# A change to a kernel

A Trainium2 kernel in raw Bass. Each change is traced through the code before it is run; then its result is given, and at the end why.

## The inputs

From the reference program:

~~~python
kernel_name = 'mk_adaln_d1_jaxref_r8_2db6c0'
_drawn_inputs = setup_inputs
def setup_inputs(seed: int=0):
    np.random.seed(seed)
    _w = jnp.asarray
    def _L0_attn_setup():
        import jax, jax.numpy as jnp
        import numpy as np
        BH = 32
        BW = 32
        key = jax.random.key(seed)
        k1, k2, k3, k4 = jax.random.split(key, 4)
        B, S, K, N = (2, 256, 512, 512)
        data = jax.random.normal(k1, (B, S, K), dtype=jnp.float32)
        weight = jax.random.normal(k2, (N, K), dtype=jnp.float32) * 0.02
        bias = jax.random.normal(k3, (N,), dtype=jnp.float32) * 0.02
        Nb, Kb = (N // BH, K // BW)
        block_on = jax.random.uniform(k4, (Nb, Kb)) < 0.3
        mask = jnp.repeat(jnp.repeat(block_on, BH, axis=0), BW, axis=1).astype(jnp.int32)
        return {'data': data, 'mask': mask, 'weight': weight, 'bias': bias}
    _L0_attn_in = _L0_attn_setup()
    def _L0_ffn_setup():
        import jax, jax.numpy as jnp
        import numpy as np
        DIM = 512
        HID = 1376
        R = 16
        SCALING = 32.0 / 16.0
        def _lora_linear(x, w, a, b):
            base = jnp.einsum('bsd,od->bso', x, w)
            low = jnp.einsum('bsr,or->bso', jnp.einsum('bsd,rd->bsr', x, a), b)
            return base + low * SCALING
        key = jax.random.key(seed)
        ks = jax.random.split(key, 10)
        s_in = 1.0 / np.sqrt(DIM)
        s_hid = 1.0 / np.sqrt(HID)
        return {'x': jax.random.normal(ks[0], (4, 256, DIM), jnp.float32), 'w1': jax.random.normal(ks[1], (HID, DIM), jnp.float32) * s_in, 'w3': jax.random.normal(ks[2], (HID, DIM), jnp.float32) * s_in, 'w2': jax.random.normal(ks[3], (DIM, HID), jnp.float32) * s_hid, 'lora_A1': jax.random.normal(ks[4], (R, DIM), jnp.float32) * s_in, 'lora_B1': jax.random.normal(ks[5], (HID, R), jnp.float32) * 0.02, 'lora_A3': jax.random.normal(ks[6], (R, DIM), jnp.float32) * s_in, 'lora_B3': jax.random.normal(ks[7], (HID, R), jnp.float32) * 0.02, 'lora_A2': jax.random.normal(ks[8], (R, HID), jnp.float32) * s_hid, 'lora_B2': jax.random.normal(ks[9], (DIM, R), jnp.float32) * 0.02}
    _L0_ffn_in = _L0_ffn_setup()
    _L0_c = _w((lambda *s: np.random.randn(*s).astype(np.float32) * 0.05)(2, 512))
    _L0_wmod = _w((lambda *s: np.random.randn(*s).astype(np.float32) * 0.05)(512, 6 * 512) * 512 ** (-0.5))
    _d = {'L0_attn_data': _L0_attn_in['data'], 'L0_attn_mask': _L0_attn_in['mask'], 'L0_attn_weight': _L0_attn_in['weight'], 'L0_attn_bias': _L0_attn_in['bias'], 'L0_ffn_w1': _L0_ffn_in['w1'], 'L0_ffn_w3': _L0_ffn_in['w3'], 'L0_ffn_w2': _L0_ffn_in['w2'], 'L0_ffn_lora_A1': _L0_ffn_in['lora_A1'], 'L0_ffn_lora_B1': _L0_ffn_in['lora_B1'], 'L0_ffn_lora_A3': _L0_ffn_in['lora_A3'], 'L0_ffn_lora_B3': _L0_ffn_in['lora_B3'], 'L0_ffn_lora_A2': _L0_ffn_in['lora_A2'], 'L0_ffn_lora_B2': _L0_ffn_in['lora_B2'], 'L0_c': _L0_c, 'L0_wmod': _L0_wmod}
    _x0 = _d['L0_attn_data']
    _d['L0_attn_data'] = jax.random.normal(jax.random.fold_in(jax.random.key(seed), 1), (2, 512, 512), dtype=_x0.dtype)
    del _x0
    return _d
def setup_inputs(seed=0):
    import zlib
    import numpy as np
    out = dict(_drawn_inputs(seed))
    spreads = {}
    factors = {'L0_attn_bias': 8.0}
    for name, (base, spread) in spreads.items():
        noise = np.random.default_rng([zlib.crc32(name.encode()), seed]).standard_normal(out[name].shape)
        drawn = base * np.exp(spread * noise) if base else spread * noise
        out[name] = jnp.asarray(drawn.astype(out[name].dtype))
    for name, factor in factors.items():
        out[name] = (out[name] * factor).astype(out[name].dtype)
    return out
~~~

## The kernel

This version passes the check below. Parts that the changes do not touch are left out, as marked.

~~~python
from contextlib import ExitStack
import numpy as np
import concourse.bass as bass
from concourse import mybir
P = 128
ALU = mybir.AluOpType
ACT = mybir.ActivationFunctionType
AX = mybir.AxisListType
F32 = mybir.dt.float32
F32R = mybir.dt.float32r
I32 = mybir.dt.int32
B, S, D, HID, R = 2, 512, 512, 1376, 16
BLOCK = 32
SCALING = 32.0 / 16.0
EPS = 1e-05
GATE_MIN = 0.25
KT = D // P
T = S // P
TILES = B * T
NORMS = 2 * TILES
HT = -(-HID // P)
WIDTH = [min(P, HID - j * P) for j in range(HT)]
NB = D // BLOCK
HALF = D // 2
SLOTS = 4
WARM_MATMULS = 12
RANKS = 4 * R
QUAD = 32
SHIFT_A, SCALE_A, GATE_A, SHIFT_F, SCALE_F, GATE_F = range(6)
# ... lines 30 to 33 left out
LORA_COLS = LORA_A2 + A2_COLS
LORA_CUTS = [(LORA_B13, LORA_B13 + 2 * P), (LORA_A13, LORA_A2 + P), (LORA_B13 + 2 * P, LORA_A13),
             (LORA_B2, LORA_B13), (LORA_A2 + P, LORA_COLS)]
LORA_A = (1, 4)
LORA_LATE = (2, 4)
def lora_start(n):
    return sum(hi - lo for i, (lo, hi) in enumerate(LORA_CUTS[0:n]) if (i in LORA_LATE) == (n in LORA_LATE))
LORA_RAW = lora_start(3) + 2 * D
ROWS = 6
SELECT, UV_SELECT = 0, KT
KEEP_B = UV_SELECT + P
KEEP_A, KEEP_UV, HALF_ON = KEEP_B + 1, KEEP_B + 2, KEEP_B + 3
CONST_COLS = HALF_ON + 2
ALL_ROWS = B * ROWS
TILE_ROWS = (T - 1) * QUAD + ALL_ROWS
ORDER = (2, 3, 0, 1)
NORM_A, NORM_F = (0, 2), (1, 3)
X1_POOL = (0, 1)
WHOLE_DVE = (0, 1)
X2_POOL = (0, 1, 2, T, T + 2)
STEP_TURN = {5: 0, 6: 1, 7: 2, 8: 3}
def piece_mid(s):
    return (1, 2) if s == 2 else None
def piece_late(s):
    return (0, 2) if s == 1 else (s, 2) if 2 <= s < HT else None
def pieces_up(s):
    return [(s + 1, 0), (s + 1, 1)] if s + 1 < HT else []
PIECES = [(0, 0), (0, 1)]
for step in range(HT):
    PIECES += pieces_up(step) + [p for p in (piece_mid(step), piece_late(step)) if p]
PIECE = {p: r for r, p in enumerate(PIECES)}
FIRST_MERGES = 2
def side_jobs():
    jobs = []
    for s in range(HT):
        jobs += [("merge", PIECE[p]) for p in pieces_up(s) + [piece_mid(s), piece_late(s)] if p]
        if s == 0:
            jobs.append(("gate", 1))
        if s in STEP_TURN:
            jobs.append(("turn", STEP_TURN[s]))
    return jobs
SIDE_JOBS = side_jobs()
SIDE = {job: n for n, job in enumerate(SIDE_JOBS)}
def build(nc, x, x_cols, mask, weight, bias, ffn, lora, c, wmod_ca, wmod_sa, wmod, identity, consts, out):
# ... lines 78 to 80 left out
    with ExitStack() as ctx:
        def sb(name, shape, dt=F32, at=ctx):
            return at.enter_context(nc.sbuf_tensor(name, shape, dt))
        def sem(name):
            return ctx.enter_context(nc.semaphore(name))
        xt = sb("xt", [P, B, T, D])
        ht_hi = [sb(f"ht_hi{b}", [P, KT, S], F32R) for b in range(B)]
        ht_lo = [sb(f"ht_lo{b}", [P, KT, S], F32R) for b in range(B)]
# ... lines 89 to 99 left out
        stats = sb("stats", [P, 4, 2, 6])
        total = sb("total", [P, T])
        moments = sb("moments", [P, 4, T, 2])
        rstd = sb("rstd", [P, 4, T])
        exponent = sb("exponent", [P, T])
        centre = sb("centre", [P, 2])
        half_on = sb("half_on", [P, 2])
        def weight_tiles(js, at):
            for j in js:
                up_hi.append(sb(f"w13_hi{j}", [P, KT, 2, WIDTH[j]], F32R, at))
                up_lo.append(sb(f"w13_lo{j}", [P, KT, 2, WIDTH[j]], F32R, at))
                down_hi.append(sb(f"w2_hi{j}", [P, D], F32R, at))
                down_lo.append(sb(f"w2_lo{j}", [P, D], F32R, at))
        up_hi, up_lo, down_hi, down_lo = [], [], [], []
        weight_tiles(range(1), ctx)
        with ExitStack() as early:
# ... lines 116 to 133 left out
            block_ones = sb("block_ones", [P, P], at=early)
            hbuf = sb("hbuf", [P, 2, S], at=early)
            const = sb("const", [P, CONST_COLS], at=early)
            lora_raw = sb("lora_raw", [P, LORA_RAW], at=early)
# ... lines 138 to 144 left out
        acc = [ctx.enter_context(nc.psum_tensor(f"acc{t}", [P, D], F32)) for t in range(T)]
        up_a = ctx.enter_context(nc.psum_tensor("up_a", [P, S], F32))
        up_b = ctx.enter_context(nc.psum_tensor("up_b", [P, S], F32))
        side = [ctx.enter_context(nc.psum_tensor(f"side{n}", [P, 512], F32)) for n in range(2)]
# ... lines 149 to 152 left out
        const_loaded = sem("const_loaded")
        ident_loaded = sem("ident_loaded")
        bias_loaded = sem("bias_loaded")
        x_loaded = [[sem(f"x_loaded{b}_{t}") for t in range(T)] for b in range(B)]
        xc_loaded = [[sem(f"xc_loaded{b}_{k}") for k in range(KT)] for b in range(B)]
        mask_loaded = [sem(f"mask_loaded{k}") for k in range(KT)]
# ... lines 159 to 172 left out
        half_on_ready = sem("half_on_ready")
# ... lines 174 to 214 left out
        gate_row_loaded = [[sem(f"gate_row_loaded{n}_{b}") for b in range(B)] for n in range(2)]
        summed = sem("summed")
        stats_ready = [sem(f"stats_ready{i}") for i in range(4)]
        moments_ready = [sem(f"moments_ready{i}") for i in range(4)]
        exponent_ready = sem("exponent_ready")
        variance_ready = [sem(f"variance_ready{i}") for i in range(4)]
# ... lines 221 to 250 left out
        def f32(ap):
            return ap.bitcast(F32)
        def x_high_done(b, k):
            if b == 0:
                return (x_high_ready[0], k) if k else (x_first_ready, 1)
            return x_high_ready[1], k + 1
        def norm_values(b):
            tiles = norm_cols[:].rearrange("p (t c) -> p t c", t=T)
            return tiles[:, :, b * ROWS:(b + 1) * ROWS]
        def x_chunk(b, k):
            return (work, raw)[b][:, k]
        def scale_col(b, k):
            return uv_cols[:, k, 2 * b:2 * b + 1]
        def weight_parts(r):
            j, n = PIECES[r]
            if n < 2:
                half = slice(n * KT // 2, (n + 1) * KT // 2)
                src = raw[:, r % SLOTS, 0:KT * WIDTH[j]].rearrange("p (k m n) -> p k m n", k=KT // 2, m=2)
                return src, up_hi[j][:, half], up_lo[j][:, half]
            return raw[0:WIDTH[j], r % SLOTS], down_hi[j][0:WIDTH[j]], down_lo[j][0:WIDTH[j]]
        def lora_place(n):
            start, (lo, hi) = lora_start(n), LORA_CUTS[n]
            place = ca_sb[:].rearrange("p q k n -> p (q k n)") if n in LORA_LATE else lora_raw
            return place[:, start:start + hi - lo]
        def turn_bank(q):
            return (up_a, up_b, side[0], side[1])[q]
        def merge_bank(r):
            return (up_b, up_a)[r] if r < FIRST_MERGES else side[SIDE[("merge", r)] % 2]
        def h_done(q):
            by_dve = sum(n in WHOLE_DVE for n in range(q + 1))
            return (h_by_dve, by_dve) if q in WHOLE_DVE else (h_by_act, q + 1 - by_dve)
        def x1_done(i):
            by_pool = sum(m in X1_POOL for m in range(i + 1))
            return (x1_by_pool, by_pool) if i in X1_POOL else (x1_by_dve, i + 1 - by_pool)
        def x2_done(n):
            by_pool = sum(m in X2_POOL for m in range(n + 1))
            return (x2_by_pool, by_pool) if n in X2_POOL else (x2_by_dve, n + 1 - by_pool)
        def gate_bank(n):
            return side[SIDE[("gate", 1)] % 2] if n else up_b
        def moments_bank(b):
            return side[0] if b else up_b
        def load_gates(queue, n, b):
            dst = gate_row if n else gate_row_a[b]
            for q in range(KT):
                row = q * QUAD + b
                queue.dma_start(dst[:, q * P:(q + 1) * P],
                                (gates_a, gates_f)[n][row:row + 1].unsqueeze(1).broadcast_to([1, P, P])
                                ).then_inc(gate_row_loaded[n][b], 16)
        block = ctx.enter_context(nc.Block())
        @block.sync
        def _(sp):
            def load_x(b):
                for t in range(T):
                    sp.dma_start(xt[:, b, t], x_rows[b, :, t]).then_inc(x_loaded[b][t], 16)
            def load_x_chunk(b, k):
                sp.dma_start(x_chunk(b, k), x_cols[b, :, k]).then_inc(xc_loaded[b][k], 16)
            def load_lora(n):
                lo, hi = LORA_CUTS[n]
                if n in LORA_LATE:
                    sp.wait_ge(ca_out, KT)
                sp.dma_start(lora_place(n), lora[:, lo:hi]).then_inc(lora_loaded[n], 16)
            def load_mod(lo, hi, loaded):
                sp.dma_start(wmod_sb[:, :, (lo - GATE_A) * D:(hi - GATE_A) * D], wmod_rows[:, :, lo * D:hi * D]
                             ).then_inc(loaded, 16)
            for k in range(KT):
                sp.dma_start(mask_sb[:, k], mask[:, k]).then_inc(mask_loaded[k], 16)
                sp.dma_start(ca_sb[:, k], wmod_ca[:, k]).then_inc(ca_loaded[k], 16)
                sp.dma_start(wa[:, k], weight[:, k]).then_inc(wa_loaded[k], 16)
                load_x_chunk(0, k)
            load_x(0)
            load_x_chunk(1, 0)
            sp.dma_start(sa_sb[:], wmod_sa).then_inc(sa_loaded, 16)
            for k in range(1, KT):
                load_x_chunk(1, k)
            load_mod(GATE_A, SHIFT_F, wmod_ga_loaded)
            load_lora(0)
            load_lora(1)
            load_x(1)
            load_mod(SHIFT_F, GATE_F, wmod_f_loaded)
            for r in range(3 * HT):
                if r == 2:
                    load_lora(2)
                    load_lora(3)
                    load_mod(GATE_F, GATE_F + 1, wmod_gf_loaded)
                elif r == 4:
                    sp.wait_ge(gates_ready, 1)
                    load_gates(sp, 0, 1)
                    load_lora(4)
                if r >= SLOTS:
                    sp.wait_ge(w_ready, r - SLOTS + 1)
                else:
                    sp.wait_ge(x_low_ready[1], r + 1)
                sp.dma_start(raw[:, r % SLOTS], ffn[r]).then_inc(raw_loaded[r % SLOTS], 16)
            for b in range(B):
                sp.wait_ge(*((down_gated, T) if b else (gates_ready, 2)))
                load_gates(sp, 1, b)
            for n in range(TILES):
                sp.wait_ge(*x2_done(n))
                sp.dma_start(out_rows[n // T, :, n % T], xt[:, n // T, n % T]).then_inc(stored, 16)
            sp.wait_ge(stored, 16 * TILES)
        @block.gpsimd
        def _(pool):
            nc.gpsimd.memset(silu_c[:], 0.0).then_inc(silu_c_cleared, 1)
            nc.gpsimd.memset(bias_sb[:], 0.0).then_inc(bias_cleared, 1)
            nc.gpsimd.memset(uv_cols[:], 0.0).then_inc(uv_cols_cleared, 1)
            nc.gpsimd.memset(f32(norm_cols[:]), 0.0).then_inc(norm_cols_cleared, 1)
            nc.gpsimd.memset(exponent[:], -0.5).then_inc(exponent_ready, 1)
            def root(i, at):
                n, count = at.stop, at.stop - at.start
                if i == NORM_A[1]:
                    pool.wait_ge(moments_ready[i], T + 1)
                    nc.gpsimd.tensor_scalar(rstd[:, i, at], moments[:, i, at, 1], 1.0 / D, EPS, ALU.mult, ALU.add
                                            ).then_inc(variance_ready[i], count)
                else:
                    pool.wait_ge(moments_ready[i], n)
                    nc.gpsimd.tensor_scalar(rstd[:, i, at], moments[:, i, at, 1], EPS, None, ALU.add
                                            ).then_inc(variance_ready[i], count)
                pool.wait_ge(variance_ready[i], n)
                nc.gpsimd.tensor_tensor(rstd[:, i, at], rstd[:, i, at], exponent[:, 0:count], ALU.pow
                                        ).then_inc(rstd_ready[i], count)
            def x_low(k):
                pool.wait_ge(x_high_ready[1], k + 1)
                nc.gpsimd.tensor_tensor(ht_lo[1][:, k], x_chunk(1, k), f32(ht_hi[1][:, k]), ALU.subtract
                                        ).then_inc(x_low_ready[1], 1)
            def low(t):
                pool.wait_ge(high_ready, KT + t + 1)
                src = work[:, t].rearrange("p (k s) -> p k s", k=KT)
                tile = (slice(None), slice(None), slice(t * P, (t + 1) * P))
                nc.gpsimd.tensor_tensor(ht_lo[1][tile], src, f32(ht_hi[1][tile]), ALU.subtract
                                        ).then_inc(low_by_pool, 1)
            def spread(j):
                w = WIDTH[j]
                pool.wait_ge(parts_ready, 1 if j < 2 else 3)
                pool.wait_ge(half_on_ready, 1)
                if j:
                    pool.wait_ge(merge_out, PIECE[j - 1, 1] + 1)
                for n in range(2):
                    nc.gpsimd.tensor_scalar(b13[:, n, 0:w],
                                            f32(parts[:, LORA_B13 + j * P:LORA_B13 + j * P + w]),
                                            half_on[:, n:n + 1], None, ALU.mult).then_inc(b13_ready, 1)
            def add_x1(i):
                pool.wait_ge(attn_gated, i + 1)
                t = ORDER[i]
                nc.gpsimd.tensor_tensor(xt[:, 0, t], mid[t], xt[:, 0, t], ALU.add).then_inc(x1_by_pool, 1)
            def add_x2(n):
                b, t = divmod(n, T)
                pool.wait_ge(down_gated, n + 1)
                nc.gpsimd.tensor_tensor(xt[:, b, t], work[:, t], xt[:, b, t], ALU.add).then_inc(x2_by_pool, 1)
            pool.wait_ge(exponent_ready, 1)
            x_low(0)
            root(NORM_A[0], slice(0, T))
            for k in range(1, KT):
                x_low(k)
            for i in X1_POOL:
                add_x1(i)
            spread(0)
            root(NORM_A[1], slice(0, T))
            root(NORM_F[0], slice(0, 2))
            root(NORM_F[0], slice(2, T))
            spread(1)
            spread(2)
            spread(3)
            spread(4)
            spread(5)
            root(NORM_F[1], slice(0, 2))
            spread(6)
            root(NORM_F[1], slice(2, T))
            spread(7)
            low(0)
            spread(8)
            low(1)
            spread(9)
            low(2)
            spread(10)
            low(3)
            for n in range(TILES):
                if n in X2_POOL:
                    add_x2(n)
        @block.scalar
        def _(act):
            act.dma_start(ct[:], c).then_inc(c_loaded, 16)
            act.wait_ge(c_loaded, 16)
            act.wait_ge(silu_c_cleared, 1)
            nc.scalar.activation(silu_c[:, :, 0:B], ct[:, 0:KT], ACT.Silu).then_inc(silu_c_ready, 1)
            act.dma_start(ident[:], identity).then_inc(ident_loaded, 16)
            act.wait_ge(bias_cleared, 1)
            for b in range(B):
                act.dma_start(bias_sb[2 * b + 1:2 * b + 2], bias).then_inc(bias_loaded, 16)
            def ca_evacuate(k):
                act.wait_ge(ca_out, k + 1)
                if k:
                    act.wait_ge(ca_cols_out, k)
                nc.scalar.activation(mod_rows[:, 0:P], up_b[:, 0:P], ACT.Copy).then_inc(ca_rows_ready, 1)
            def sa_evacuate():
                act.wait_ge(sa_out, 1)
                act.wait_ge(ca_cols_out, KT)
                nc.scalar.activation(mod_rows[:, 0:P], up_b[:, 0:P], ACT.Copy).then_inc(sa_rows_ready, 1)
            def mod_evacuate():
                act.wait_ge(mod_out, 1)
                act.wait_ge(gates_ready, 1)
                nc.scalar.activation(mod_rows[:], up_b[:, 0:HALF], ACT.Copy).then_inc(mod_rows_ready, 1)
            def x_high(b, k):
                act.wait_ge(xc_loaded[b][k], 16)
                nc.scalar.activation(ht_hi[b][:, k], x_chunk(b, k), ACT.Copy).then_inc(x_high_ready[b], 1)
            def masked_weight_high(b, k):
                act.wait_ge(wa_masked, k + 1)
                act.wait_ge(ca_ready, k + 1)
                nc.scalar.activation(wa_hi[b][:, k], wa[:, k], ACT.Identity, scale=scale_col(b, k)
                                     ).then_inc(wa_high_ready[b], 1)
            def sums():
                i = NORM_A[1]
                for t in range(T):
                    act.wait_ge(x_loaded[1][t], 16)
                    if t >= 2:
                        act.wait_ge(summed, t - 1)
                    nc.scalar.activation(hbuf[:, t % 2], xt[:, 1, t], ACT.Copy, accum_out=total[:, t:t + 1]
                                         ).then_inc(summed, 1)
                act.wait_ge(summed, T)
                nc.scalar.activation(total[:], total[:], ACT.Copy, scale=-1.0 / D).then_inc(summed, 1)
                act.wait_ge(summed, T + 1)
                nc.scalar.activation(moments[:, i, :, 0], total[:], ACT.Copy, scale=-1.0).then_inc(moments_ready[i], 1)
                for t in range(T):
                    if t >= 2:
                        act.wait_ge(moments_ready[i], t)
                    nc.scalar.activation(hbuf[:, t % 2], xt[:, 1, t], ACT.Square, bias=total[:, t:t + 1],
                                         accum_out=moments[:, i, t, 1:2]).then_inc(moments_ready[i], 1)
            def norm_rows_evacuate(b):
                act.wait_ge(norm_rows_out, b + 1)
                if b:
                    act.wait_ge(attn_out, T)
                nc.scalar.activation(norm_rows[0:TILE_ROWS], moments_bank(b)[0:TILE_ROWS], ACT.Copy
                                     ).then_inc(norm_rows_ready, 1)
            def uv_high():
                act.wait_ge(uv_selected, 1)
                nc.scalar.activation(uv_parts[:], up_a[:], ACT.Copy).then_inc(uv_high_ready, 1)
            def gate_abs(n):
                act.wait_ge(gate_out, n + 1)
                act.wait_ge(*((cols_out, 1) if n else (sa_cols_out, 1)))
                nc.scalar.activation(mod_rows[:, 0:P], gate_bank(n)[:, 0:P], ACT.Abs, scale=2.0
                                     ).then_inc(gate_abs_ready, 1)
            def high(q):
                act.wait_ge(turned, q + 1)
                act.wait_ge(cols_ready, 1)
                act.wait_ge(attn_out, T)
                nc.scalar.activation(ht_hi[0][:, q], turn_bank(q)[:], ACT.Identity, bias=shift[:, q, 0:1],
                                     scale=one_plus[:, q, 0:1]).then_inc(high_ready, 1)
            def whole(q):
                act.wait_ge(high_ready, q + 1)
                act.wait_ge(low_by_dve, q - 1)
                nc.scalar.activation(hbuf[:, q % 2], turn_bank(q)[:], ACT.Identity, bias=shift[:, q, 0:1],
                                     scale=one_plus[:, q, 0:1]).then_inc(h_by_act, 1)
            def modulate_tile(t):
                act.wait_ge(turned, KT + t + 1)
                act.wait_ge(cols_ready, 1)
                src = side[SIDE[("turn", t)] % 2]
                for k in range(KT):
                    last = nc.scalar.activation(
                        work[:, t, k * P:(k + 1) * P], src[:, k * P:(k + 1) * P], ACT.Identity,
                        bias=shift[:, k, 1:2], scale=one_plus[:, k, 1:2])
                last.then_inc(h_by_act, 1)
                act.wait_ge(*h_done(KT + t))
                act.wait_ge(attn_out, TILES)
                nc.scalar.activation(ht_hi[1][:, :, t * P:(t + 1) * P], work[:, t].rearrange("p (k s) -> p k s", k=KT),
                                     ACT.Copy).then_inc(high_ready, 1)
            def norm(i):
                act.wait_ge(centre_ready, i + 1)
                nc.scalar.activation(work[:, ORDER[i]], xt[:, 0, ORDER[i]], ACT.Identity, bias=centre[:, i:i + 1],
                                     scale=rstd[:, NORM_F[0], i:i + 1]).then_inc(normed_by_act, 1)
            def weight_high(r):
                act.wait_ge(merged, r + 1)
                src, dst, _ = weight_parts(r)
                nc.scalar.activation(dst, src, ACT.Copy).then_inc(w_high_ready, 1)
            def lora_high(n):
                lo, hi = LORA_CUTS[n]
                act.wait_ge(lora_loaded[n], 16)
                nc.scalar.activation(parts[:, lo:hi], lora_place(n), ACT.Copy).then_inc(parts_high_ready, 1)
            ca_evacuate(0)
            act.dma_start(const[:], consts).then_inc(const_loaded, 16)
            masked_weight_high(0, 0)
            for k in range(1, KT):
                ca_evacuate(k)
                x_high(0, k)
                masked_weight_high(0, k)
                masked_weight_high(1, k - 1)
            masked_weight_high(1, 3)
            x_high(1, 0)
            sa_evacuate()
            x_high(1, 1)
            x_high(1, 2)
            x_high(1, 3)
            gate_abs(0)
            lora_high(0)
            norm_rows_evacuate(0)
            uv_high()
            lora_high(1)
            act.wait_ge(gate_spread, 1)
            nc.scalar.activation(gate_row_a[0], up_b[:], ACT.Copy).then_inc(gate_copied, 1)
            sums()
            mod_evacuate()
            weight_high(0)
            norm_rows_evacuate(1)
            norm(0)
            norm(1)
            weight_high(1)
            for q in range(KT):
                high(q)
            for q in range(KT):
                if q not in WHOLE_DVE:
                    whole(q)
            lora_high(2)
            for s in range(B * HT):
                w = WIDTH[s % HT]
                act.wait_ge(h1_out, s + 1)
                if s:
                    act.wait_ge(g_low_ready, s)
                nc.scalar.activation(g[0:w], up_a[0:w], ACT.Silu).then_inc(silu_ready, 1)
                for at in pieces_up(s):
                    weight_high(PIECE[at])
                if piece_mid(s):
                    weight_high(PIECE[piece_mid(s)])
                act.wait_ge(g_ready, s + 1)
                nc.scalar.activation(g_hi[s % 2][0:w], g[0:w], ACT.Copy).then_inc(g_high_ready, 1)
                if piece_late(s):
                    weight_high(PIECE[piece_late(s)])
                if s == 0:
                    gate_abs(1)
                    lora_high(3)
                elif s == 1:
                    lora_high(4)
                if s in STEP_TURN:
                    modulate_tile(STEP_TURN[s])
        @block.vector
        def _(dve):
            nc.vector.memset(f32(g_hi[0][:]), 1.0).then_inc(warm_ready, 1)
            nc.vector.memset(block_ones[:], 0.0).then_inc(blocks_cleared, 1)
            dve.wait_ge(blocks_cleared, 1)
            for n in range(P // BLOCK):
                at = slice(n * BLOCK, (n + 1) * BLOCK)
                nc.vector.memset(block_ones[at, at], 1.0).then_inc(blocks_ready, 1)
            def moment(i, n, src):
                if n >= 2:
                    dve.wait_ge(moments_ready[i], n - 1)
                nc.vector.bn_stats(stats[:, i, n % 2], src).then_inc(stats_ready[i], 1)
                dve.wait_ge(stats_ready[i], n + 1)
                nc.vector.bn_aggr(moments[:, i, n], stats[:, i, n % 2]).then_inc(moments_ready[i], 1)
            def moment_a(b, t):
                dve.wait_ge(x_loaded[b][t], 16)
                moment(NORM_A[b], t, xt[:, b, t])
            def norm(b, n, t):
                i = NORM_F[b]
                dve.wait_ge(rstd_ready[i], n + 1)
                nc.vector.tensor_scalar(work[:, t], xt[:, b, t], moments[:, i, n, 0:1], rstd[:, i, n:n + 1],
                                        ALU.subtract, ALU.mult).then_inc(normed, 1)
            def centres():
                dve.wait_ge(rstd_ready[NORM_F[0]], 2)
                nc.vector.scalar_tensor_tensor(centre[:], moments[:, NORM_F[0], 0:2, 0], -1.0, rstd[:, NORM_F[0], 0:2],
                                               ALU.mult, ALU.mult).then_inc(centre_ready, 2)
            def norm_parts(b):
                i = NORM_A[b]
                dve.wait_ge(rstd_ready[i], T)
                dve.wait_ge(norm_cols_cleared, 1)
                variance = moments[:, i, :, 1]
                if b:
                    nc.vector.tensor_scalar(variance, variance, 1.0 / D, None, ALU.mult).then_inc(sums_scaled, 1)
                    dve.wait_ge(sums_scaled, 1)
                nc.vector.scalar_tensor_tensor(variance, variance, EPS, rstd[:, i], ALU.add, ALU.mult
                                               ).then_inc(deviation_ready, 1)
                dve.wait_ge(deviation_ready, b + 1)
                if b:
                    dve.wait_ge(norm_rows_out, 1)
                    nc.vector.memset(f32(norm_values(0)), 0.0).then_inc(norm_first_cleared, 1)
                cols = norm_values(b).rearrange("p t (v c) -> p t v c", v=2)
                nc.vector.tensor_copy(cols[:, :, :, 0:2], moments[:, NORM_A[b]].unsqueeze(3).broadcast_to([P, T, 2, 2])
                                      ).then_inc(norm_high_ready, 1)
                dve.wait_ge(norm_high_ready, b + 1)
                nc.vector.tensor_tensor(cols[:, :, :, 2], moments[:, NORM_A[b]], f32(cols[:, :, :, 0]), ALU.subtract
                                        ).then_inc(norm_cols_ready, 1)
            def low(q):
                dve.wait_ge(high_ready, q + 1)
                dve.wait_ge(*h_done(q))
                nc.vector.tensor_tensor(ht_lo[0][:, q], hbuf[:, q % 2], f32(ht_hi[0][:, q]), ALU.subtract
                                        ).then_inc(low_by_dve, 1)
            def whole(q):
                dve.wait_ge(high_ready, q + 1)
                nc.vector.tensor_scalar(hbuf[:, q % 2], turn_bank(q)[:], one_plus[:, q, 0:1], shift[:, q, 0:1],
                                        ALU.mult, ALU.add).then_inc(h_by_dve, 1)
            def x_low(k):
                dve.wait_ge(*x_high_done(0, k))
                nc.vector.tensor_tensor(ht_lo[0][:, k], x_chunk(0, k), f32(ht_hi[0][:, k]), ALU.subtract
                                        ).then_inc(x_low_ready[0], 1)
            def x_first():
                dve.wait_ge(xc_loaded[0][0], 16)
                nc.vector.tensor_copy(ht_hi[0][:, 0], x_chunk(0, 0)).then_inc(x_first_ready, 1)
            def columns_ca(k):
                dve.wait_ge(uv_cols_cleared, 1)
                dve.wait_ge(ca_cols_out, k + 1)
                scales = uv_cols[:, k, 0:2 * B].rearrange("p (b v) -> p b v", v=2)[:, :, 0]
                nc.vector.tensor_scalar(scales, acc[2][:, k * B:(k + 1) * B], 1.0, None, ALU.add).then_inc(ca_ready, 1)
            def columns_sa():
                dve.wait_ge(sa_cols_out, 1)
                shifts = uv_cols[:, :, 0:2 * B].rearrange("p k (b v) -> p k b v", v=2)[:, :, :, 1]
                nc.vector.tensor_copy(shifts, up_b[:, P:2 * P].rearrange("p (k r) -> p k r", k=KT)[:, :, 0:B]
                                      ).then_inc(sa_ready, 1)
            def columns_f():
                dve.wait_ge(cols_out, 1)
                src = up_b[:, 0:HALF].rearrange("p (c v h b) -> p v h c b", c=2, v=2, h=2)
                nc.vector.tensor_copy(shift[:].rearrange("p (h c) b -> p h c b", h=2), src[:, 0, :, :, 0:B])
                nc.vector.tensor_scalar(one_plus[:].rearrange("p (h c) b -> p h c b", h=2), src[:, 1, :, :, 0:B],
                                        1.0, None, ALU.add).then_inc(cols_ready, 1)
            def mask_sum(k):
                dve.wait_ge(mask_loaded[k], 16)
                nc.vector.tensor_reduce(mask_part[:, k * NB:(k + 1) * NB],
                                        mask_sb[:, k].rearrange("p (n c) -> p n c", c=BLOCK),
                                        AX.X, ALU.add).then_inc(mask_summed, 1)
# ... lines 665 to 674 left out
            def masked_weight_low(b, k):
                dve.wait_ge(wa_high_ready[b], k + 1)
                nc.vector.scalar_tensor_tensor(wa_lo[b][:, k], wa[:, k], scale_col(b, k), f32(wa_hi[b][:, k]),
                                               ALU.mult, ALU.subtract).then_inc(wa_low_ready[b], 1)
            def uv_sum():
                dve.wait_ge(uv_out, 1)
                dve.wait_ge(bias_loaded, 16 * B)
                nc.vector.tensor_tensor(uv_rows[:], up_a[:], bias_sb[:], ALU.add).then_inc(uv_rows_ready, 1)
            def uv_split():
                dve.wait_ge(uv_high_ready, 1)
                dve.wait_ge(const_loaded, 16)
                nc.vector.scalar_tensor_tensor(uv_parts[:], f32(uv_parts[:]), const[:, KEEP_UV:KEEP_UV + 1],
                                               up_a[:], ALU.mult, ALU.add).then_inc(uv_ready, 1)
            def gates_of(n):
                dst = (gates_a, gates_f)[n]
                dve.wait_ge(gate_abs_ready, n + 1)
                nc.vector.tensor_scalar(dst[:], gate_bank(n)[:, 0:P], 0.0, -0.5, ALU.is_ge, ALU.add
                                        ).then_inc(gate_sign_ready, 1)
                dve.wait_ge(gate_sign_ready, n + 1)
                nc.vector.scalar_tensor_tensor(dst[:], mod_rows[:, 0:P], 2 * GATE_MIN, dst[:], ALU.max, ALU.mult
                                               ).then_inc(gates_ready, 1)
            def lora_part(n):
                lo, hi = LORA_CUTS[n]
                keep = KEEP_A if n in LORA_A else KEEP_B
                dve.wait_ge(parts_high_ready, n + 1)
                dve.wait_ge(const_loaded, 16)
                nc.vector.scalar_tensor_tensor(parts[:, lo:hi], f32(parts[:, lo:hi]), const[:, keep:keep + 1],
                                               lora_place(n), ALU.mult, ALU.add).then_inc(parts_ready, 1)
            def attn_gate(b, i):
                t = ORDER[i]
                dve.wait_ge(attn_out, b * T + i + 1)
                dve.wait_ge(rstd_ready[NORM_A[b]], T)
                if b:
                    dve.wait_ge(gate_row_loaded[0][b], 16 * KT)
                    dve.wait_ge(*x1_done(i))
                else:
                    dve.wait_ge(gate_copied, 1)
                nc.vector.scalar_tensor_tensor(mid[b * T + t], attn[b][t][:], rstd[:, NORM_A[b], t:t + 1], gate_row_a[b],
                                               ALU.mult, ALU.mult).then_inc(attn_gated, 1)
            def add_x1(b, i):
                t = ORDER[i]
                dve.wait_ge(attn_gated, b * T + i + 1)
                nc.vector.tensor_tensor(xt[:, b, t], mid[b * T + t], xt[:, b, t], ALU.add).then_inc(x1_by_dve, 1)
            def merge(r):
                src, _, _ = weight_parts(r)
                j, n = PIECES[r]
                rows = WIDTH[j] if n == 2 else P
                cols = D if n == 2 else KT * WIDTH[j]
                dve.wait_ge(raw_loaded[r % SLOTS], 16 * (r // SLOTS + 1))
                dve.wait_ge(merge_out, r + 1)
                w = raw[0:rows, r % SLOTS, 0:cols]
                nc.vector.scalar_tensor_tensor(w, merge_bank(r)[0:rows, 0:cols], SCALING, w,
                                               ALU.mult, ALU.add).then_inc(merged, 1)
            def weight_low(r):
                src, high, low_part = weight_parts(r)
                dve.wait_ge(w_high_ready, r + 1)
                nc.vector.tensor_tensor(low_part, src, f32(high), ALU.subtract).then_inc(w_ready, 1)
            def down_end(n):
                b, t = divmod(n, T)
                dve.wait_ge(down_out, n + 1)
                dve.wait_ge(gate_row_loaded[1][b], 16 * KT)
                if b:
                    dve.wait_ge(*x2_done(n - T))
                nc.vector.tensor_tensor(work[:, t], acc[t][:], gate_row[:], ALU.mult).then_inc(down_gated, 1)
                if n in X2_POOL:
                    return
                dve.wait_ge(down_gated, n + 1)
                nc.vector.tensor_tensor(xt[:, b, t], work[:, t], xt[:, b, t], ALU.add).then_inc(x2_by_dve, 1)
            mask_sum(0)
            mask_weight(0)
            columns_ca(0)
            x_first()
            x_low(0)
            mask_sum(1)
            masked_weight_low(0, 0)
            for k in range(1, KT):
                mask_weight(k)
                columns_ca(k)
                x_low(k)
                if k + 1 < KT:
                    mask_sum(k + 1)
                masked_weight_low(0, k)
            masked_weight_low(1, 0)
            for t in range(T):
                moment_a(0, t)
            masked_weight_low(1, 1)
            norm_parts(0)
            columns_sa()
            masked_weight_low(1, 2)
            uv_sum()
            gates_of(0)
            masked_weight_low(1, 3)
            lora_part(0)
            nc.vector.tensor_copy(half_on[:], const[:, HALF_ON:HALF_ON + 2]).then_inc(half_on_ready, 1)
            uv_split()
            lora_part(1)
            for i in range(T):
                attn_gate(0, i)
            for i in range(T):
                if i not in X1_POOL:
                    add_x1(0, i)
            for i in range(T):
                dve.wait_ge(*x1_done(i))
                moment(NORM_F[0], i, xt[:, 0, ORDER[i]])
                if i == 2:
                    columns_f()
            centres()
            norm_parts(1)
            merge(0)
            merge(1)
            norm(0, 2, ORDER[2])
            norm(0, 3, ORDER[3])
            weight_low(0)
            weight_low(1)
            attn_gate(1, 0)
            for q in range(KT):
                if q in WHOLE_DVE:
                    whole(q)
                low(q)
            for i in range(1, T):
                attn_gate(1, i)
            lora_part(2)
            for s in range(B * HT):
                w = WIDTH[s % HT]
                if s == 5:
                    for t in range(2, T):
                        norm(1, t, t)
                for at in pieces_up(s):
                    merge(PIECE[at])
                if s == 1:
                    lora_part(3)
                for at in pieces_up(s):
                    weight_low(PIECE[at])
                if s == 2:
                    lora_part(4)
                if piece_mid(s):
                    merge(PIECE[piece_mid(s)])
                    weight_low(PIECE[piece_mid(s)])
                dve.wait_ge(silu_ready, s + 1)
                dve.wait_ge(h3_out, s + 1)
                nc.vector.tensor_tensor(g[0:w], up_b[0:w], g[0:w], ALU.mult).then_inc(g_ready, 1)
                if piece_late(s):
                    merge(PIECE[piece_late(s)])
                dve.wait_ge(g_high_ready, s + 1)
                nc.vector.tensor_tensor(g_lo[s % 2][0:w], g[0:w], f32(g_hi[s % 2][0:w]),
                                        ALU.subtract).then_inc(g_low_ready, 1)
                if piece_late(s):
                    weight_low(PIECE[piece_late(s)])
                if s == 0:
                    gates_of(1)
                elif s == 2:
                    for i in range(T):
                        add_x1(1, i)
                elif s in (3, 4):
                    for t in (2 * s - 6, 2 * s - 5):
                        dve.wait_ge(x1_by_dve, T - len(X1_POOL) + ORDER.index(t) + 1)
                        moment(NORM_F[1], t, xt[:, 1, t])
                    if s == 4:
                        for t in range(2):
                            norm(1, t, t)
                if s == HT:
                    for n in range(T):
                        down_end(n)
            for n in range(T, TILES):
                down_end(n)
        @block.tensor
        def _(pe):
            def free_side(job):
                n = SIDE[job]
                if n < 2:
                    pe.wait_ge(*h_done(2 + n))
                else:
                    kind, index = SIDE_JOBS[n - 2]
                    if kind == "gate":
                        pe.wait_ge(gates_ready, 2)
                    elif kind == "turn":
                        pe.wait_ge(*h_done(KT + index))
                    else:
                        pe.wait_ge(merged, index + 1)
                return side[n % 2]
            def turn(q):
                pe.wait_ge(normed, 2)
                pe.wait_ge(normed_by_act, 2)
# ... lines 858 to 865 left out
            def turn_tile(t):
                dst = free_side(("turn", t))
                pe.wait_ge(normed, 2 + t + 1)
                for k in range(KT):
                    last = nc.tensor.transpose(dst[:, k * P:(k + 1) * P], work[:, t, k * P:(k + 1) * P], ident[:])
                last.then_inc(turned, 1)
            def rows_ca(k):
                pe.wait_ge(ca_loaded[k], 16)
                if k:
                    pe.wait_ge(ca_rows_ready, k)
                for i in range(KT):
                    last = nc.tensor.matmul(up_b[i * QUAD:(i + 1) * QUAD, 0:P], silu_c[:, i], ca_sb[:, k, i],
                                            start=True, stop=True)
                last.then_inc(ca_out, 1)
            def columns_ca(k):
                pe.wait_ge(ca_rows_ready, k + 1)
                if k:
                    pe.wait_ge(ca_ready, k)
                nc.tensor.matmul(acc[2][:, k * B:(k + 1) * B], mod_rows[:, 0:P], ct[:, KT], start=True, stop=True
                                 ).then_inc(ca_cols_out, 1)
            def rows_sa():
                pe.wait_ge(sa_loaded, 16)
                pe.wait_ge(ca_rows_ready, KT)
                for k in range(KT):
                    for q in range(KT):
                        last = nc.tensor.matmul(up_b[q * QUAD:(q + 1) * QUAD, 0:P], silu_c[:, k],
                                                sa_sb[:, k, q * P:(q + 1) * P], start=(k == 0), stop=(k == KT - 1))
                last.then_inc(sa_out, 1)
            def columns_sa():
                pe.wait_ge(sa_rows_ready, 1)
                pe.wait_ge(ident_loaded, 16)
                nc.tensor.transpose(up_b[:, P:2 * P], mod_rows[:, 0:P], ident[:]).then_inc(sa_cols_out, 1)
            def uv():
                pe.wait_ge(sa_ready, 1)
                pe.wait_ge(block_on_ready, KT)
                pe.wait_ge(wa_masked, KT)
                for k in range(KT):
                    last = nc.tensor.matmul(up_a[k * QUAD:(k + 1) * QUAD], uv_cols[:, k], wa[:, k],
                                            start=True, stop=True)
                last.then_inc(uv_out, 1)
            def uv_select():
                pe.wait_ge(uv_rows_ready, 1)
                pe.wait_ge(const_loaded, 16)
                nc.tensor.matmul(up_a[:], const[:, UV_SELECT:UV_SELECT + P], uv_rows[:],
                                 start=True, stop=True).then_inc(uv_selected, 1)
            def turn_moments(b):
                pe.wait_ge(norm_cols_ready, b + 1)
                pe.wait_ge(*((attn_gated, T) if b else (gates_ready, 1)))
                dst = moments_bank(b)
                for t in range(T):
                    last = nc.tensor.transpose(dst[0:TILE_ROWS, t * P:(t + 1) * P],
                                               f32(norm_cols[:, t * P:t * P + TILE_ROWS]), ident[:])
                last.then_inc(norm_rows_out, 1)
            def mod_rows_f():
                pe.wait_ge(wmod_f_loaded, 16)
                pe.wait_ge(gate_copied, 1)
                for k in range(KT):
                    for q in range(4):
                        at = ((SHIFT_F, SCALE_F)[q // 2] - GATE_A) * D + q % 2 * HALF
                        last = nc.tensor.matmul(up_b[q * QUAD:(q + 1) * QUAD, 0:HALF], silu_c[:, k],
                                                wmod_sb[:, k, at:at + HALF], start=(k == 0), stop=(k == KT - 1))
                last.then_inc(mod_out, 1)
            def columns_f():
                pe.wait_ge(mod_rows_ready, 1)
                for c in range(2):
                    last = nc.tensor.transpose(up_b[:, c * P:(c + 1) * P], mod_rows[:, c * P:(c + 1) * P], ident[:])
                last.then_inc(cols_out, 1)
# ... lines 933 to 946 left out
            def spread_gate():
                pe.wait_ge(gates_ready, 1)
                pe.wait_ge(norm_rows_ready, 1)
                for q in range(KT):
                    last = nc.tensor.matmul(up_b[:, q * P:(q + 1) * P],
                                            const[:, SELECT + q:SELECT + q + 1].broadcast_to([P, P]),
                                            gates_a[:], start=True, stop=True)
                last.then_inc(gate_spread, 1)
            def mask_blocks(k):
                blocks = slice(k * NB, (k + 1) * NB)
                pe.wait_ge(mask_summed, k + 1)
                if k:
                    pe.wait_ge(block_on_ready, k)
                nc.tensor.matmul(up_a[:, blocks], block_ones[:], mask_part[:, blocks],
                                 start=True, stop=True).then_inc(mask_out, 1)
            def attend(b, k, m, tiles):
# ... lines 963 to 970 left out
                for t in tiles:
                    if b and k == 0 and m == 0 and t in ORDER[0:2]:
                        pe.wait_ge(attn_gated, ORDER.index(t) + 1)
                    nc.tensor.matmul(attn[b][t][:], h[b][:, k, t * P:(t + 1) * P], w[b][:, k],
                                     start=(k == 0 and m == 0), stop=False)
            def attend_end(b):
                pe.wait_ge(norm_rows_ready, b + 1)
                pe.wait_ge(uv_ready, 1)
                for t in ORDER:
                    rows = slice(t * QUAD, t * QUAD + ALL_ROWS)
                    nc.tensor.matmul(attn[b][t][:], norm_rows[rows, t * P:(t + 1) * P], uv_parts[rows],
                                     start=False, stop=True).then_inc(attn_out, 1)
            def merge(r):
                j, n = PIECES[r]
                w = WIDTH[j]
                if r == 0:
                    pe.wait_ge(cols_ready, 1)
                elif r == 1:
                    pe.wait_ge(uv_ready, 1)
                else:
                    free_side(("merge", r))
                dst = merge_bank(r)
                if n < 2:
                    pe.wait_ge(b13_ready, 2 * (j + 1))
                    for k in range(KT // 2):
                        at = LORA_A13 + (n * KT // 2 + k) * P
                        last = nc.tensor.matmul(dst[:, k * 2 * w:(k + 1) * 2 * w], parts[:, at:at + P],
                                                b13[:, :, 0:w], start=True, stop=True)
                else:
                    pe.wait_ge(parts_ready, 4 if j < 2 else len(LORA_CUTS))
                    at, b2 = LORA_A2 + (j // 2) * P, LORA_B2 + j % 2 * D
                    last = nc.tensor.matmul(dst[0:w], parts[:, at:at + w], parts[:, b2:b2 + D], start=True, stop=True)
                last.then_inc(merge_out, 1)
# ... lines 1004 to 1015 left out
            def up_rest(s, n, dst, signal):
                b, j = divmod(s, HT)
                w = WIDTH[j]
                for k in range(KT):
                    if s == 0:
                        pe.wait_ge(low_by_dve, k + 1)
                    last = nc.tensor.matmul(dst[0:w], up_hi[j][:, k, n], ht_lo[b][:, k],
                                            start=False, stop=(k == KT - 1))
                last.then_inc(signal, 1)
            def up(s, n, dst, signal):
                up_high(s, n, dst)
                up_rest(s, n, dst, signal)
# ... lines 1028 to 1040 left out
            def warm(count):
                for _ in range(count):
                    nc.tensor.matmul(acc[3][:], g_hi[0][:, 0:P], g_hi[0][:], start=True, stop=True)
# ... lines 1044 to 1135 left out
def launch_inputs(x, mask, weight, bias, w1, w3, w2, a1, b1, a3, b3, a2, b2, c, wmod):
    def by_feature(m):
        return m.reshape(KT, P, -1).transpose(1, 0, 2)
# ... lines 1139 to 1144 left out
    def stack(rows):
        return np.tile(rows, (RANKS // R, 1))
# ... lines 1147 to 1173 left out
    return {
# ... lines 1175 to 1177 left out
        "weight": by_feature(weight.T),
        "bias": bias.reshape(1, D),
        "ffn": ffn,
        "lora": lora,
# ... lines 1182 to 1188 left out
def kernel(L0_attn_data, L0_attn_mask, L0_attn_weight, L0_attn_bias, L0_ffn_w1, L0_ffn_w3, L0_ffn_w2,
# ... lines 1190 to 1198 left out
    for name, a in launch_inputs(*(np.asarray(g) for g in given)).items():
        a = np.ascontiguousarray(a)
        arrays[f"in_{name}"] = a
        args[name] = nc.dram_tensor(f"in_{name}", a.shape, mybir.dt.from_np(a.dtype), kind="ExternalInput").ap()
    out = nc.dram_tensor("out", (B, S, D), F32, kind="ExternalOutput").ap()
# ... lines 1204 to 1206 left out
~~~

## The check

Each version is built for the chip and then run in the instruction-level simulator with its race detector on. The run must end, and the outputs must be finite and agree with the reference within bounds. A version can fail by a data race, a semaphore race, a deadlock, NaN or inf, wrong values, a read of memory that it has not written, or a refusal by the build. The simulator fills memory that was never written with NaN and refuses most reads of bytes that still belong to an earlier tile.

## Change 1, to the kernel above

~~~diff
--- before.py
+++ after.py
@@ -323,9 +323,9 @@
             for k in range(1, KT):
                 load_x_chunk(1, k)
             load_mod(GATE_A, SHIFT_F, wmod_ga_loaded)
+            load_x(1)
             load_lora(0)
             load_lora(1)
-            load_x(1)
             load_mod(SHIFT_F, GATE_F, wmod_f_loaded)
             for r in range(3 * HT):
                 if r == 2:
@@ -457,23 +457,24 @@
                 act.wait_ge(ca_ready, k + 1)
                 nc.scalar.activation(wa_hi[b][:, k], wa[:, k], ACT.Identity, scale=scale_col(b, k)
                                      ).then_inc(wa_high_ready[b], 1)
-            def sums():
+            def row_sum(t):
+                act.wait_ge(x_loaded[1][t], 16)
+                if t >= 2:
+                    act.wait_ge(summed, t - 1)
+                nc.scalar.activation(hbuf[:, t % 2], xt[:, 1, t], ACT.Copy, accum_out=total[:, t:t + 1]
+                                     ).then_inc(summed, 1)
+            def means():
                 i = NORM_A[1]
-                for t in range(T):
-                    act.wait_ge(x_loaded[1][t], 16)
-                    if t >= 2:
-                        act.wait_ge(summed, t - 1)
-                    nc.scalar.activation(hbuf[:, t % 2], xt[:, 1, t], ACT.Copy, accum_out=total[:, t:t + 1]
-                                         ).then_inc(summed, 1)
                 act.wait_ge(summed, T)
                 nc.scalar.activation(total[:], total[:], ACT.Copy, scale=-1.0 / D).then_inc(summed, 1)
                 act.wait_ge(summed, T + 1)
                 nc.scalar.activation(moments[:, i, :, 0], total[:], ACT.Copy, scale=-1.0).then_inc(moments_ready[i], 1)
-                for t in range(T):
-                    if t >= 2:
-                        act.wait_ge(moments_ready[i], t)
-                    nc.scalar.activation(hbuf[:, t % 2], xt[:, 1, t], ACT.Square, bias=total[:, t:t + 1],
-                                         accum_out=moments[:, i, t, 1:2]).then_inc(moments_ready[i], 1)
+            def square_sum(t):
+                i = NORM_A[1]
+                if t >= 2:
+                    act.wait_ge(moments_ready[i], t)
+                nc.scalar.activation(hbuf[:, t % 2], xt[:, 1, t], ACT.Square, bias=total[:, t:t + 1],
+                                     accum_out=moments[:, i, t, 1:2]).then_inc(moments_ready[i], 1)
             def norm_rows_evacuate(b):
                 act.wait_ge(norm_rows_out, b + 1)
                 if b:
@@ -539,13 +540,19 @@
             x_high(1, 2)
             x_high(1, 3)
             gate_abs(0)
-            lora_high(0)
+            row_sum(0)
+            row_sum(1)
             norm_rows_evacuate(0)
             uv_high()
-            lora_high(1)
+            row_sum(2)
             act.wait_ge(gate_spread, 1)
             nc.scalar.activation(gate_row_a[0], up_b[:], ACT.Copy).then_inc(gate_copied, 1)
-            sums()
+            row_sum(3)
+            means()
+            lora_high(0)
+            lora_high(1)
+            for t in range(T):
+                square_sum(t)
             mod_evacuate()
             weight_high(0)
             norm_rows_evacuate(1)
@@ -764,18 +771,19 @@
             uv_sum()
             gates_of(0)
             masked_weight_low(1, 3)
-            lora_part(0)
             nc.vector.tensor_copy(half_on[:], const[:, HALF_ON:HALF_ON + 2]).then_inc(half_on_ready, 1)
             uv_split()
-            lora_part(1)
             for i in range(T):
                 attn_gate(0, i)
+            lora_part(0)
             for i in range(T):
                 if i not in X1_POOL:
                     add_x1(0, i)
             for i in range(T):
                 dve.wait_ge(*x1_done(i))
                 moment(NORM_F[0], i, xt[:, 0, ORDER[i]])
+                if i == 1:
+                    lora_part(1)
                 if i == 2:
                     columns_f()
             centres()
~~~

### Trace

1. Hunks in order.
- SP: `load_x(1)` moves ahead of `load_lora(0)` and `load_lora(1)`. This touches `xt[:, 1]`, `x_loaded[1]`, `lora_raw` and `lora_loaded`.
- ACT definitions: `sums` becomes `row_sum(t)`, `means()` and `square_sum(t)`. These touch `hbuf`, `total`, `moments[:, 1]`, `summed` and `moments_ready[1]`.
- ACT order: row sums are placed between the evacuations, and `lora_high(0)` and `lora_high(1)` move behind `means()`. This touches `parts` and `parts_high_ready`.
- DVE order: `lora_part(0)` moves from before the `half_on` copy to after the four `attn_gate(0, i)`. `lora_part(1)` moves into the moment loop at i == 1. This touches `parts`, `parts_ready`, `const` and `const_loaded`.

2. SP. Can `load_x(1)` stall, or overwrite something in use? Its four DMAs carry no wait and write `xt[:, 1, t]`, each with its own semaphore. Printed readers wait on `x_loaded[1][t]` at 16. `load_lora(0)` and `load_lora(1)` have n outside `LORA_LATE`, so they wait on nothing either. Only arrival times shift.

3. ACT row sums. `row_sum(0)` and `row_sum(1)` write hbuf slots 0 and 1 and total columns 0 and 1. `row_sum(2)` reuses slot 0 after `summed` ≥ 1, and `row_sum(3)` reuses slot 1 after `summed` ≥ 2. ACT is a strict FIFO and only these increments occur, so each count names its instruction. Do the instructions placed between them touch the same bytes? `norm_rows_evacuate(0)` writes `norm_rows`, `uv_high` writes `uv_parts`, and the gate copy writes `gate_row_a[0]`; none is `hbuf` or `total`.

4. Means and squares. `means()` waits on `summed` at 4, scales `total` to reach 5, waits for 5 and writes the means, which takes `moments_ready[1]` to 1. `square_sum(0)` and `square_sum(1)` need `total` finished, and the wait for 5 gives that. `square_sum(2)` waits for 2, which is the mean plus square 0; `square_sum(3)` waits for 3, which adds square 1. Pool's `root` waits for T + 1 = 5, the full total. The hbuf slots of the row sums were finished at `summed` ≥ 4. The split keeps every wait.

5. Could the later `lora_high` close a cycle? ACT reaches it after `gate_spread`, `x_loaded[1]` and its own sums. `gate_spread` needs `gates_ready` 1 and `norm_rows_ready` 1. DVE issues `gates_of(0)` before either lora part, and ACT evacuates the norm rows before either `lora_high`. DVE's `attn_gate(0, i)` needs `gate_copied`, which ACT signals before `lora_high(0)`. DVE then waits on `parts_high_ready` 1, whose only remaining inputs are `lora_loaded[0]` and the row sums. No printed wait points back to DVE's lora part.

6. Pool. It runs `add_x1(0)`, `add_x1(1)`, then `spread(0)`, which waits on `parts_ready` 1 and `half_on_ready` 1. The adds need `attn_gated` 1 and 2, both given before `lora_part(0)`. DVE's `x1_done(0)` and `x1_done(1)` are `x1_by_pool` 1 and 2, issued before `spread(0)`. `lora_part(1)` at i == 1 needs only `parts_high_ready` 2. No cycle appears in the printed streams; the main PE sequence is left out.

7. Does `merge(0)` on PE still see cut 1 of `parts`, which holds LORA_A13? Its waits are `cols_ready` 1 and `b13_ready` 2. `b13_ready` follows only `parts_ready` 1, so it covers cut 0 alone. `cols_ready` comes from DVE's `columns_f()` at i == 2, and `lora_part(1)` stands at i == 1. Between them `moment` for i = 2 waits on its own `stats_ready`. The Trainium skill's VectorE page says the next op does not start until the pipe empties, but warns that this is not a visibility fence for an unguarded same-engine read. Here the reader is behind a completion increment of a later DVE op with others in between. `columns_f` itself signals both its writes with the second one's increment. The new placement before `columns_f()` therefore keeps this cover.

8. Counts of `parts_ready`. The parts are still issued as 0, 1, 2, 3, 4, and ACT's highs likewise. `lora_part(0)` waits for 1 and `lora_part(1)` for 2. `spread(0)` and `spread(1)` read columns of cut 0, 2 * P wide, at `parts_ready` 1. The counts agree.

9. The waits that left with the moved `lora_part(0)` are `dve.wait_ge(parts_high_ready, 1)` and `dve.wait_ge(const_loaded, 16)`. The next instruction is now `nc.vector.tensor_copy(half_on[:], const[:, HALF_ON:HALF_ON + 2])`. It reads `const`, written by `act.dma_start(const[:], consts).then_inc(const_loaded, 16)`. Does DVE meet another wait on `const_loaded` first? The calls just ahead of it are `columns_sa`, `masked_weight_low(1, 2)`, `uv_sum`, `gates_of(0)` and `masked_weight_low(1, 3)`. Their waits are `sa_cols_out`, `uv_out`, `bias_loaded`, `gate_abs_ready`, `gate_sign_ready` and `wa_high_ready[1]`. None is `const_loaded`. `uv_split`, which has that wait, comes after the copy. `mask_weight` is left out.

10. Is there an order through another engine? ACT issues the const DMA before the activations that feed DVE, but issue is not arrival: the DMA page ties landing to the full semaphore increment. ACT never waits on `const_loaded`. `bias_loaded` and `x_loaded` belong to other DMAs, and the DMA page says completion is not FIFO per issuing engine. PE waits on `const_loaded` in `uv_select`, after `uv_rows_ready`. That would help DVE only if `uv_select` precedes the gate matmuls whose `gate_out` leads to `gate_abs_ready`. `gate_rows` and the PE sequence are left out. ACT runs `gate_abs(0)`, then `norm_rows_evacuate(0)`, then `uv_high`, which hints that `uv_select` comes after the gate matmuls, but does not settle it.

11. On the printed lines the copy has no edge from the DMA that fills `const`. By time the DMA is probably finished long before, so the values would be right; the missing order is what a race detector reports. A never-written read would need a very late DMA.

12. Remaining place: `lora_part(0)` and `lora_part(1)` keep their own const and high waits, and `lora_raw` is read later than before. The printed writers of `up_hi[1]` onward follow `merged`, which DVE issues after both parts.

13. Weighing: the sums, the counts and the `merge(0)` cover hold, and no cycle is seen. The one exposed access is the `half_on` copy, whose `const_loaded` wait went away with `lora_part(0)`. Only an unseen PE order, or a wait inside `mask_weight` or `gate_rows`, would restore it. The forecast is a data race on `const` between the DMA write and DVE's read, with a pass left possible by those unseen lines.

Verdict before the run: it fails with a data race (chance of passing: 32 in 100).

### Result

The version failed with a data race.

~~~text
RaceCondition: Single-core race (core 0)
READ(const) without proper synchronization with prior op WRITE(const) that updates const_loaded to 16, but this READ only waited on const_loaded >= 0. The prior op is SDMA packets on HWDGE queue of Activation (qActDynamicHW) engines 0,1,2,3,4,5,6,7,8,9,10,11,12,13,14,15 (#4 on engine 0).
Prior Instruction I-317 : ACT DMACopy out=[dt.float32@const_set:[[137, 128], [1, 137]]] in=[dt.float32@in_consts_set:[[137, 128], [1, 137]]] queue=qActDynamicHW mode=Copy oob_is_err=True cce_op=AluOpType.bypass single_packet=False ant_dge_precooked=True  update:S[const_loaded]+=16
Current Instruction I-762 : DVE TensorCopy out=[dt.float32@half_on_set:[[2, 128], [1, 2]]] in=[dt.float32@const_set+135:[[137, 128], [1, 2]]]  update:S[half_on_ready]++1
~~~

## Trying a fix

Steps 9 to 11 found this. I-762 is the `half_on` copy, reading `const` from column 135 (`HALF_ON`); I-317 is ACT's DMA of `consts`. The message's `const_loaded >= 0` is DVE's knowledge there, against the DMA's 16. The copy needs its own wait for 16.

~~~diff
--- before.py
+++ after.py
@@ -772,4 +772,5 @@
             gates_of(0)
             masked_weight_low(1, 3)
+            dve.wait_ge(const_loaded, 16)
             nc.vector.tensor_copy(half_on[:], const[:, HALF_ON:HALF_ON + 2]).then_inc(half_on_ready, 1)
             uv_split()
~~~

The added wait puts the copy after the full increment of the only printed DMA on `const_loaded`. It cannot close a cycle: ACT issues that DMA right after `ca_evacuate(0)`, and no count changes. `uv_split` and both lora parts keep their waits. The remaining risk is a second fault that this one hid, chiefly the cover of `parts` cut 1 for `merge(0)`, or an unseen PE line that relied on the old order of the lora parts. Chance of passing: 84 in 100.

The patched version passed the check.

The run confirms that the one added wait removes the race and that no hidden fault showed; the patched version was not run on a chip. The patch cures the fault and keeps all of change 1's moves. DVE now waits for `const_loaded` at the `half_on` copy, ahead of the same wait in `uv_split`. The wait could also stand earlier in DVE's queue.

## Why change 1 failed

The deciding rule is in the Trainium skill's DMA page: only the full increment shows that all of a DMA's data has landed, and issue order alone does not show it. In the kernel before change 1 the copy had no wait of its own either; `lora_part(0)`, standing just before it in DVE's queue, supplied one.

A chip has the same missing edge and could copy stale columns into `half_on`. Probably the DMA is long finished by then, so the damage would be rare; not run.

The trace in hindsight. Steps 9 and 11 decided it: step 9 listed the waits that left with `lora_part(0)`, found the bare `half_on` copy and noted that the wait in `uv_split` comes too late.

Step 2 is false in "Printed readers wait on `x_loaded[1][t]` at 16": of the readers of `xt[:, 1, t]` that run, only `row_sum` does. `square_sum` reads it behind `means()`, which waits on `summed`, and later DVE readers rely on other semaphores. The conclusion about the load is unharmed.

Steps 1 and 4 name the wrong index: step 1 in `moments[:, 1]`, both in `moments_ready[1]`. `NORM_A` is `(0, 2)`, so `i = NORM_A[1]` is 2, and the code uses `moments[:, 2]` and `moments_ready[2]`. The counts in step 4 hold for that semaphore.

Step 6 says that `lora_part(1)` needs only `parts_high_ready` 2. It also waits on `const_loaded` at 16, which `uv_split` has already met, so no cycle follows.

Step 10 left open whether PE's `uv_select`, with its wait on `const_loaded`, came before the gate matmuls, because `gate_rows` and PE's main sequence are left out. The message settles that no such path reached DVE. It also settles the doubt about `mask_weight`. The pass of the patched version agrees with the other findings of step 13: the sums, the counts and the cover of `merge(0)` hold, and there is no cycle.

To carry over. When a call that contains waits is moved later on an engine's queue, check each instruction it used to precede for an operand, written by a DMA or by another instruction, whose only order after that write came from a wait inside that call.
